# A change to a kernel

A Trainium2 kernel in raw Bass. Each change is traced through the code before it is run; then its result is given, and at the end why.

## The inputs

From the reference program:

~~~python
kernel_name = 'mk_gps_d2_gnn_r8_1a3e74'
~~~

The reference program's inputs, by name, type and shape:

~~~text
x: float32 [6250, 256]
src: int32 [200000]
dst: int32 [200000]
edge_weight: float32 [200000]
L0_gnn_Wq: float32 [256, 25]
L0_gnn_bq: float32 [25]
L0_gnn_Wk: float32 [256, 25]
L0_gnn_bk: float32 [25]
L0_mix_Wqkv: float32 [768, 256]
L0_mix_ln1_g: float32 [256]
L0_mix_ln1_b: float32 [256]
L0_mix_W1: float32 [256, 256]
L0_mix_b1: float32 [256]
L0_mix_W2: float32 [256, 256]
L0_mix_b2: float32 [256]
L0_mix_ln2_g: float32 [256]
L0_mix_ln2_b: float32 [256]
L0_ffn_attention_mask: float32 [8, 1, 1, 512]
L0_ffn_wr: float32 [256, 1]
L0_ffn_br: float32 [1]
L0_ffn_w1: float32 [256, 1024]
L0_ffn_b1: float32 [1024]
L0_ffn_w2: float32 [1024, 256]
L0_ffn_b2: float32 [256]
L1_gnn_W: float32 [256, 256]
L1_gnn_b: float32 [256]
L1_mix_Wq: float32 [256, 256]
L1_mix_Wk: float32 [256, 256]
L1_mix_Wv: float32 [256, 256]
L1_mix_Wm: float32 [256, 256]
L1_mix_W1: float32 [512, 512]
L1_mix_W2: float32 [512, 256]
L1_mix_g1: float32 [256]
L1_mix_b1: float32 [256]
L1_mix_g2: float32 [256]
L1_mix_b2: float32 [256]
L1_ffn_Wr: float32 [256, 8]
L1_ffn_br: float32 [8]
L1_ffn_W1: float32 [8, 256, 512]
L1_ffn_b1: float32 [8, 512]
L1_ffn_W2: float32 [8, 512, 256]
L1_ffn_b2: float32 [8, 256]
L1_ffn_gamma: float32 [256]
L1_ffn_beta: float32 [256]
~~~

## The kernel

This version passes the check below. Parts that the changes do not touch are left out, as marked.

~~~python
import concourse.bass as bass
from concourse import mybir
from contextlib import ExitStack
import numpy as np
F32 = mybir.dt.float32
I32 = mybir.dt.int32
BF16 = mybir.dt.bfloat16
U16 = mybir.dt.uint16
ALU = mybir.AluOpType
ACT = mybir.ActivationFunctionType
AX = mybir.AxisListType
P = 128
N, D, E = 6250, 256, 200000
KF = D // P
B = 125
NB = N // B
CH = 2
NC = NB // CH
TOK = CH * B
SUB = 4
G = P * SUB
NG = -(-E // G)
EP = NG * G
EC = EP // P
NS = NG + NB - 1
RING = 8
LAG = 4
AHEAD = 6
RW = 3
SMALL = 25
HEADS, HD = 8, 32
# ... lines 32 to 34 left out
SLOT = 17
# ... lines 36 to 40 left out
R, R_DVE = 5, 3
class Steps:
    def __init__(self, eng, sem):
        self.eng, self.sem, self.base, self.n = eng, sem, 0, 0
# ... lines 45 to 48 left out
    def mark(self, ins):
        ins.then_inc(self.sem, 1)
        self.n += 1
    def all(self):
        self.eng.wait_ge(self.sem, self.base + self.n)
def settle(pool, cell, settled, before):
    pool.wait_ge(settled, before)
    pool.tensor_tensor(cell, cell, cell, ALU.add).then_inc(settled, 1)
class loop:
    def __init__(self, eng, times, steps=None, per=0):
        self.eng, self.times, self.steps, self.per = eng, times, steps, per
# ... lines 60 to 73 left out
def gps_kernel(nc, A, out):
    ctx = ExitStack()
    phase_sems = []
    def sem(name):
        held = nc.semaphore(name)
        phase_sems.append((held, held.__enter__()))
        return phase_sems[-1][1]
    def pool_dma_sem(name):
        return ctx.enter_context(nc.semaphore(name))
    def end_phase():
        with nc.Block() as block:
            @block.sync
            def _(sp):
                for _, s in phase_sems:
                    sp.sem_clear(s)
        while phase_sems:
            phase_sems.pop()[0].__exit__(None, None, None)
    def sb(c, name, shape, dt=F32):
        return c.enter_context(nc.sbuf_tensor(name, shape, dt))
    def pb(c, name, shape=(P, 512), dt=F32):
        return c.enter_context(nc.psum_tensor(name, list(shape), dt))
    def one(ap):
        return ap.rearrange("p a n -> p (a n)")
# ... lines 97 to 99 left out
    table1 = nc.dram_tensor("table1", [N, D], F32).ap()
    spill_rec = [nc.dram_tensor(f"spill_rec{i}", [P, EC, RW], F32).ap() for i in range(2)]
    spill_pos = [nc.dram_tensor(f"spill_pos{i}", [P, EC], I32).ap() for i in range(2)]
    rec_d = [nc.dram_tensor(f"records{i}", [EP, RW], F32).ap() for i in range(2)]
    with ctx:
# ... lines 105 to 107 left out
        iota_n = sb(ctx, "iota_n", [P, B])
# ... lines 109 to 111 left out
        cell = sb(ctx, "cell", [1, 1], I32)
# ... lines 113 to 116 left out
        step_blk = [sb(ctx, f"step_blk{i}", [1, NS], I32) for i in range(2)]
        step_grp = [sb(ctx, f"step_grp{i}", [1, NS], I32) for i in range(2)]
        first_step = [sb(ctx, f"first_step{i}", [1, NG + 1], I32) for i in range(2)]
        step_node = [sb(ctx, f"step_node{i}", [P, NS]) for i in range(2)]
        X = sb(ctx, "X", [B, NB, D])
        room = sb(ctx, "room", [P, NB, D])
        U = room[0:B, :, :]
# ... lines 124 to 132 left out
        WIDE = 442
        pos = piece(EC)
        posi = piece(EC, I32)
        scratch = scratch_of(piece, WIDE)
        blkf = piece(EC, BF16)
# ... lines 138 to 140 left out
        def own_room(p, n, after=False):
# ... lines 142 to 226 left out
                loaded = [sem(f"head_loaded_{n}") for n in ("dst", "src", "wgt")]
# ... lines 228 to 385 left out
                    def _(sp):
                        with sp.If(sp.value_load(fallen[0:1, 0:1], min_val=0, max_val=EP) > 0):
                            sp.wait_ge(pos_done, -(-EC // WIDE))
                            sp.dma_start(spill_pos[0], blki[:, :]).then_inc(stored, 16)
                            sp.wait_ge(stored, 16)
                            mv.sp(sp)
                    @block.gpsimd
                    def _(pool):
                        with pool.If(pool.value_load(fallen[0:1, 0:1], min_val=0, max_val=EP) > 0):
                            mv.pool(pool)
# ... lines 396 to 473 left out
            def solve(self, dve, st):
                st(dve.tensor_scalar(self.var[:, :], self.mv[:, :, 1], LN_EPS, None, ALU.add))
                st(dve.tensor_scalar(self.half[:, :], self.var[:, :].bitcast(I32), 1, None, ALU.logical_shift_right))
                st(dve.tensor_scalar(self.guess[:, :], self.half[:, :], -1.0, float(0x5f3759df), ALU.mult, ALU.add))
                for _ in range(3):
                    st(dve.scalar_tensor_tensor(self.sq[:, :], self.r, -0.5, self.r, ALU.mult, ALU.mult))
                    st(dve.tensor_tensor(self.sq[:, :], self.sq[:, :], self.var[:, :], ALU.mult))
                    st(dve.scalar_tensor_tensor(self.r, self.sq[:, :], 1.5, self.r, ALU.add, ALU.mult))
# ... lines 482 to 493 left out
        def chunk_of(tile, k):
            return tile[0:B, k * CH:(k + 1) * CH, :]
# ... lines 496 to 534 left out
        def first_layer(edge, turns, batches):
            with ExitStack() as c:
# ... lines 537 to 570 left out
                with nc.Block() as block:
                    @block.sync
                    def _(sp):
                        done = 0
                        for i, (first, n, before) in enumerate(batches):
                            take = min(turns, before) - done
                            mv.sp(sp, done, take)
                            done += take
                            sp.wait_ge(spilled[i], 16)
                        if done < turns:
                            mv.sp(sp, done, turns - done)
                    @block.gpsimd
                    def _(pool):
                        mv.pool(pool)
# ... lines 585 to 760 left out
                    def _(dve):
# ... lines 762 to 814 left out
                        for t in range(NC + 3):
# ... lines 816 to 843 left out
                            if t < NC:
                                dve.wait_ge(m_mm, t + 1)
                                dve.wait_ge(x1_done, t)
                                messages(dve, st, u, z, psM).then_inc(u_done, 1)
                                dve.wait_ge(u_done, t + 1)
# ... lines 849 to 852 left out
                        dve.tensor_copy(nshift[:, :], ones[0:B, 0:CH]).then_inc(ended, 1)
                        dve.wait_ge(ended, 1)
                        dve.tensor_copy(U[:, 0:NB // 2, :], XN[0:B, 0:NB // 2, :])
        def second_layer(edge_l, turns, batches):
            BITS = 16
            with ExitStack() as c:
                free = [0]
                def room_of(p, n, dt=F32):
                    w = n // 2 if dt in (BF16, U16) else n
# ... lines 862 to 878 stand in the diff
                bits, cand = sb(c, "b_bits", [B, 3], I32), sb(c, "b_cand", [B, 3], I32)
                z = sb(c, "b_z", [B, CH, HEADS])
                norm, norm_o = Rsqrt(c, "b_norm", CH), Rsqrt(c, "b_norm_o", CH)
                nshift = sb(c, "b_nshift", [B, CH])
                wide = max(n for _, n, _ in batches)
                first_col = batches[0][0]
                H0 = free[0]
# ... lines 886 to 896 stand in the diff
                    nonlocal early
                    early += n
                    assert early <= H0 + 4000
# ... lines 900 to 902 left out
                v_sb = over_h(B, 2 * CH * KF * (P + 1)).rearrange("p (r g d) -> p r g d", r=2, g=CH * KF)
# ... lines 904 to 910 stand in the diff
                    return words[0:p, late - n:late]
                xR = words[:, H0:H0 + 4 * KF * TOK].rearrange("p (r f t) -> p r f t", r=4, f=KF)
                e2_sb = words[:, H0 + 2000:H0 + 2000 + KF * TOK]
                qT = words[:, H0 + 2500:H0 + 2500 + KF * TOK].rearrange("p (f t) -> p f t", f=KF)
                u = words[0:B, H0 + 3000:H0 + 3000 + CH * D].rearrange("p (b d) -> p b d", b=CH)
                uT = over_pos(P, KF * TOK).rearrange("p (f t) -> p f t", f=KF)
# ... lines 917 to 928 stand in the diff
                    sem("b_" + x) for x in ("turned", "xT", "h_mm", "h", "y_mm", "fin", "norm_x", "xn", "pos_own", "positions", "stored"))
                k_mm, v_mm, w_mm, a_mm, low, e_done, v_done, k_done, w_out, rows_free, setup, fold_mm = (
                    sem("b_" + x) for x in ("k_mm", "v_mm", "w_mm", "a_mm", "low", "e", "v", "k", "w_out", "rows_free", "setup", "fold_mm"))
                w_stored = [sem(f"b_w_stored{i}") for i in range(2)]
# ... lines 933 to 947 stand in the diff
                        done = 0
                        for i, (first, n, before) in enumerate(batches):
                            take = min(turns, before) - done
                            mv.sp(sp, done, take)
                            done += take
                            sp.wait_ge(pos_done, i + 1)
# ... lines 954 to 962 stand in the diff
# ... lines 963 to 978 left out
                        for k in range(NC):
# ... lines 980 to 988 left out
# ... lines 989 to 995 stand in the diff
                                last = pe.matmul(ps[:, 256 + i:257 + i], wm1[:, KF + j, i * P:(i + 1) * P], oF[:, j:j + 1], start=(j == 0), stop=(j == KF - 1))
# ... lines 997 to 1005 left out
                        for k in range(NC):
                            pe.wait_ge(xT_done, NC + k + 1)
                            for ps_, w_, lo, held, n in ((psK, wkv, 0, k_done, k_mm), (psV, wkv, D, v_done, v_mm), (psW, wp, 0, w_out, w_mm)):
                                pe.wait_ge(held, k)
# ... lines 1010 to 1017 left out
# ... lines 1018 to 1023 stand in the diff
                        for t in range(NC + 2):
# ... lines 1025 to 1032 left out
                            if t >= 2:
                                pe.wait_ge(m_done, t - 1)
# ... lines 1035 to 1038 left out
                            if 1 <= t <= NC:
                                pe.wait_ge(u_done, t)
                                if t >= 2:
                                    pe.wait_ge(mT_done, t - 1)
# ... lines 1043 to 1063 stand in the diff
                                                         kvd[:, f, :], start=True, stop=True)
                                last.then_inc(m_mm, 1)
                            if t + 1 < NC:
# ... lines 1067 to 1081 stand in the diff
                                pe.wait_ge(fin2, k)
                                for b in range(CH):
                                    for f in range(4):
# ... lines 1085 to 1098 stand in the diff
                        for r in range(R_DVE, NB, R):
# ... lines 1100 to 1191 left out
                    def _(dve):
# ... lines 1193 to 1195 left out
                        for r in range(NB + 1):
                            at = st.n
# ... lines 1198 to 1248 left out
                        dve.tensor_scalar(eq[:, :], w[:, :], thr[:, 0:1], None, ALU.is_equal).then_inc(eq_done, 1)
# ... lines 1250 to 1257 left out
                        st(dve.tensor_tensor(cum[:, :], cum[:, :], tot[:, :], ALU.subtract))
                        st(dve.tensor_tensor(cum[:, :], cum[:, :], ps[0:B, 64:64 + NB], ALU.add))
# ... lines 1260 to 1266 stand in the diff
                        st.mark(dve.tensor_tensor(offset[:, :], offset[:, :], gcn_b[:, :], ALU.add))
                        st.all()
                        dve.tensor_copy(nshift[:, :], ones[0:B, 0:CH]).then_inc(sel_done, 1)
                        dve.wait_ge(sel_done, 1)
                        steps = Steps(dve, pos_own)
# ... lines 1272 to 1275 left out
                        at = 0
# ... lines 1277 to 1284 left out
                        for k in range(NC):
# ... lines 1286 to 1297 left out
                            dve.scalar_tensor_tensor(nshift[:, :], norm.mv[:, :, 0], -1.0, norm.r, ALU.mult, ALU.mult).then_inc(norm_x, 1)
                            scans((k + 1) * 7 // 3 if k < 11 else 2 * NC // 2 + k - 10)
# ... lines 1300 to 1305 stand in the diff
                        st.all()
# ... lines 1307 to 1318 left out
                        for i in range(2):
# ... lines 1320 to 1338 stand in the diff
                                norm_o.solve(dve, st)
# ... lines 1340 to 1344 left out
                                dve.wait_ge(fin2, s + 1)
# ... lines 1346 to 1363 stand in the diff
                mean, half, var, rstd, shift = (sb(c, f"{name}_{x}", [B, NB]) for x in ("mean", "half", "var", "rstd", "shift"))
                own, var_done, sd_done, shift_done = (sem(name + x) for x in ("_own", "_var", "_sd", "_shift"))
                with nc.Block() as block:
                    @block.scalar
                    def _(act):
                        act.wait_ge(var_done, 1)
                        act.activation(rstd[:, :], var[:, :], ACT.Sqrt, bias=eps[0:B, 0:1]).then_inc(sd_done, 1)
                        act.wait_ge(shift_done, 1)
                        with loop(act, NB // R) as t:
                            for i in range(R_DVE, R):
                                r = bass.ds(t * R + i, 1)
                                act.activation(one(dst[0:B, r, :]), one(src[0:B, r, :]), ACT.Identity, bias=shift[:, r], scale=rstd[:, r])
# ... lines 1376 to 1390 left out
        class RowNorm:
# ... lines 1392 to 1415 left out
            def mean(self, b):
                return self.mv[:, b, 0:1]
            def rstd(self, b):
                return self.guess[:, b:b + 1].bitcast(F32)
        def transposed(c, name, srcs):
# ... lines 1421 to 1429 left out
            def turn(pe, k):
                pe.wait_ge(staged, k * n_src + n_src)
                for i in range(n_src):
                    for f in range(KF):
                        for b in range(CH):
                            at = (f * CH + b) * B
# ... lines 1436 to 1547 left out
            arrived, used, settled = (sem(f"{name}_{x}") for x in ("arrived", "used", "settled"))
            def each_group(eng, body):
                for s in range(RING):
                    body(0, s)
                with loop(eng, T - 1) as u:
                    for s in range(RING):
                        body(u + 1, s)
                for s in range(NG - T * RING):
                    body(T, s)
# ... lines 1557 to 1560 left out
                def arrive(t, s):
                    sp.wait_ge(got[s], t * (16 * SUB) + 16 * SUB)
                    sp.sem_inc(arrived, 1)
                def body(t, s):
                    load_records(sp, t * RING + s, rec_g[:, s, :, :], group_ready[s])
                    if near(t, s, -LAG):
                        arrive(*near(t, s, -LAG))
# ... lines 1568 to 1581 left out
            def group_of(eng, x):
                return eng.value_load(step_grp[which][0:1, bass.ds(x, 1)], min_val=0, max_val=NG - 1)
            def step_records(act, t, s):
                g = group_of(act, step(t, s))
                act.wait_ge(rec_free[s], t)
                load_records(act, g, rec_t[:, s, :, :], rec_ready[s])
            def slot_of(g):
                return bass.ds(g % RING, 1)
            return rows_t, rec_ready, arrived, used, sp_part, pool_part, group_of, step_records, slot_of
        def each_step(eng, steps, per, body):
            T = NS // RING
            for s in range(RING):
                body(0, s)
            with loop(eng, T - 2, steps, per) as u:
                for s in range(RING):
                    body(u + 1, s)
            for s in range(RING):
                body(T - 1, s)
        def step(t, s):
            return t * RING + s
        def near(t, s, n):
            if isinstance(t, int) and not 0 <= t * RING + s + n < NS:
                return None
            return t + (s + n) // RING, (s + n) % RING
        def begins(t, s, n=1):
            return isinstance(t, int) and t * RING + s < n
        def edge_softmax(edge):
# ... lines 1609 to 1611 left out
            with ExitStack() as c:
                rec_t = sb(c, name + "_rec", [P, RING, SUB, RW])
                lf = sb(c, name + "_lf", [P, RING, SUB])
                lk = sb(c, name + "_lk", [P, RING, SUB], BF16)
# ... lines 1616 to 1623 left out
                pE = sb(c, name + "_pE", [P, 2, SUB * B])
# ... lines 1625 to 1638 left out
                with nc.Block() as block:
                    @block.sync
                    def _(sp):
                        sp_part(sp)
                    @block.gpsimd
                    def _(pool):
                        pool_part(pool)
# ... lines 1646 to 1666 left out
                        def weights(t, s):
                            x, d = step(t, s), s % 2
                            pe.wait_ge(e_done, x + 1)
                            pe.wait_ge(p_done, x)
                            for j in range(SUB):
                                last = pe.transpose(psP[:, j * B:(j + 1) * B], pT[:, d, j * P:(j + 1) * P], ident[0:B, 0:B])
                            last.then_inc(p_turned, 1)
# ... lines 1674 to 1683 left out
                        def body(t, s):
                            if near(t, s, 1):
                                scores(*near(t, s, 1))
                            if near(t, s, 2):
                                turn(*near(t, s, 2))
                            if near(t, s, -1):
                                sums(*near(t, s, -1))
                            weights(t, s)
# ... lines 1692 to 1736 left out
                    def _(dve):
# ... lines 1738 to 1763 left out
                        def add(t, s):
                            d = s % 2
                            b = dve.value_load(step_blk[0][0:1, bass.ds(step(t, s), 1)], min_val=0, max_val=NB - 1)
                            lb, ub = l[:, bass.ds(b, 1)], one(U[:, bass.ds(b, 1), :])
# ... lines 1768 to 1777 left out
                        def body(t, s):
# ... lines 1779 to 1790 left out
                        masks(0, 1)
# ... lines 1792 to 1859 stand in the diff
            cap = float(-(-N * 125 // (n_e * 100)))
            with ExitStack() as c:
                wr = sb(c, name + "_wr", [P, KF, n_e])
                br = sb(c, name + "_br", [1, n_e])
                colsum = sb(c, name + "_colsum", [B, D])
                mT = sb(c, name + "_mT", [P, KF])
# ... lines 1866 to 1868 left out
                loaded, own, col_done, mean_mm, mT_done, lg_mm, to_exp, exp_done, w_done, w_mm = (
                    sem(f"{name}_{x}") for x in ("loaded", "own", "col", "mean_mm", "mT", "lg_mm", "to_exp", "exp", "w", "w_mm"))
                with nc.Block() as block:
                    @block.sync
                    def _(sp):
                        sp.dma_start(wr[:, :, :], A["L1_ffn_Wr"]).then_inc(loaded, 16)
                        sp.dma_start(br[:, :], A["L1_ffn_br"]).then_inc(loaded, 16)
# ... lines 1876 to 1889 left out
                    def _(act):
                        for i in range(3):
                            act.wait_ge(to_exp, i + 1)
                            k = n_e if i < 2 else 2
                            act.activation(ex[:, 0:k], lg[:, 0:k], ACT.Exp).then_inc(exp_done, 1)
# ... lines 1895 to 1925 left out
        XN = sb(ctx, "XN", [P, NB, D])
        def blk(k, b):
            return bass.ds(k * CH + b, 1)
        def scaled(dve, st, norm, dst, src_of, gain, offset, freed=None):
# ... lines 1930 to 1941 left out
        with ExitStack() as c0:
# ... lines 1943 to 1946 left out
            end_phase()
        left = EC // (2 * SLOT) - HEAD_TURNS - FIRST_TURNS
# ... lines 1949 to 1956 stand in the diff
        topw = sb(ctx, "topw", [B, 2])
# ... lines 1958 to 1960 left out
        held = {}
# ... lines 1962 to 1970 left out
        def mixed(dve, st, k, ys, b2, tmp, fin, norm, held):
            st(dve.scalar_tensor_tensor(tmp[:, :, :], ys[0], topw[:, 0:1], XN[0:B, bass.ds(k * CH, CH), :], ALU.mult, ALU.add))
            dve.scalar_tensor_tensor(tmp[:, :, :], ys[1], topw[:, 1:2], tmp[:, :, :], ALU.mult, ALU.add).then_inc(fin, 1)
# ... lines 1974 to 1990 left out
def lay_out(inputs):
# ... lines 1992 to 2002 left out
    wq, wk = a["L0_gnn_Wq"], a["L0_gnn_Wk"]
# ... lines 2004 to 2033 left out
    A = {n: nc.dram_tensor("in_" + n, v.shape, mybir.dt.from_np(v.dtype), kind="ExternalInput").ap() for n, v in arrays.items()}
# ... lines 2035 to 2038 left out
~~~

## The check

Each version is built for the chip and then run in the instruction-level simulator with its race detector on. The run must end, and the outputs must be finite and agree with the reference within bounds. A version can fail by a data race, a semaphore race, a deadlock, NaN or inf, wrong values, a read of memory that it has not written, or a refusal by the build. The simulator fills memory that was never written with NaN and refuses most reads of bytes that still belong to an earlier tile. The race detector takes semaphore waits and drains, with what follows from them, as order. Queue order serves between TensorE's matmuls and transposes, except in the row-tile case below; on another engine it does not order a compute instruction's write after an earlier compute instruction's read, whatever the distance. It also counts as data races, when nothing orders them, two engines on one PSUM bank and 32-partition quadrant, reads included; two matmuls from different row tiles of one tiling mode into one bank and quadrant; and two Pool instructions in which different Q7 cores both read or both write the same 16 partitions, the cores being counted from each operand's start partition. A wait on an engine's compute instruction covers its earlier compute instructions. Most reads of SBUF or PSUM bytes last written under another tensor's name are refused, padding included.

## Change 1, to the kernel above

~~~diff
--- before.py
+++ after.py
@@ -862,17 +862,35 @@
                     free[0] += w
                     part = words[0:p, free[0] - w:free[0]]
                     return part if dt == F32 else part.bitcast(dt)
-                wf1, wf2 = sb(c, "b_wf1", [P, KF, 4 * D]), sb(c, "b_wf2", [P, 8, D])
-                wr, wkv, wp, wm, wm2 = (sb(c, "b_" + n, s) for n, s in (
-                    ("wr", [B, D]), ("wkv", [P, KF, 2 * D]), ("wp", [P, KF, D]), ("wm", [P, KF, D]), ("wm2", [P, 4, D])))
-                wq = room_of(P, KF * D).rearrange("p (f d) -> p f d", f=KF)
+                ring = sb(c, "b_ring", [P, RING, SUB, D])
+                ring_words = ring[:, :, :, :].rearrange("p r s d -> p (r s d)")
+                ring_used = [0]
+                def ring_of(n, dt=F32):
+                    w = n // 2 if dt in (BF16, U16) else n
+                    ring_used[0] += w
+                    assert ring_used[0] <= RING * SUB * D
+                    part = ring_words[:, ring_used[0] - w:ring_used[0]]
+                    return part if dt == F32 else part.bitcast(dt)
+                wf1 = ring_of(KF * 4 * D).rearrange("p (f d) -> p f d", f=KF)
+                wf2 = ring_of(8 * D).rearrange("p (f d) -> p f d", f=8)
+                wkv = ring_of(KF * 2 * D).rearrange("p (f d) -> p f d", f=KF)
+                wr = sb(c, "b_wr", [B, D])
+                wq, wp, wm = (room_of(P, KF * D).rearrange("p (f d) -> p f d", f=KF) for _ in range(3))
                 wm1 = room_of(P, 4 * 2 * D).rearrange("p (j f) -> p j f", j=4)
+                wm2 = room_of(P, 4 * D).rearrange("p (f d) -> p f d", f=4)
+                tmp = room_of(B, CH * D).rearrange("p (b d) -> p b d", b=CH)
                 bf1, bf2, br = sb(c, "b_bf1", [P, 8]), sb(c, "b_bf2", [B, D]), sb(c, "b_br", [B, 1])
                 gF, oF, bias1 = sb(c, "b_gF", [P, KF]), sb(c, "b_oF", [P, KF]), sb(c, "b_bias1", [P, 4])
                 gain, offset, gcn_b = (sb(c, "b_" + n, [B, D]) for n in ("gain", "offset", "gcn_b"))
                 kvd = sb(c, "b_kvd", [P, KF, P + HH])
                 selw, w, v, eq, gt, tot, cum = (sb(c, "b_" + n, [B, NB]) for n in ("selw", "w", "v", "eq", "gt", "tot", "cum"))
-                stats, (mean, half, var, rstd, shift) = sb(c, "b_stats", [B, NB, 6]), (sb(c, "b_" + n, [B, NB]) for n in ("mean", "half", "var", "rstd", "shift"))
+                over_posi = ring_used[0]
+                def stat_of(n):
+                    nonlocal over_posi
+                    over_posi += n
+                    return ring_words[0:B, over_posi - n:over_posi]
+                stats = stat_of(NB * 6).rearrange("p (b n) -> p b n", n=6)
+                mean, half, var, rstd, shift = (stat_of(NB) for _ in range(5))
                 pos1, sign, kk, thr, n_ge = (sb(c, "b_" + n, [B, 1]) for n in ("pos1", "sign", "kk", "thr", "n_ge"))
                 cnt, ge3 = sb(c, "b_cnt", [B, 3]), sb(c, "b_ge3", [B, 3])
                 T, add = sb(c, "b_T", [B, 1], I32), sb(c, "b_add", [B, 1], I32)
@@ -886,11 +904,11 @@
                 hT = room_of(P, 2 * 8 * TOK).rearrange("p (r f t) -> p r f t", r=2, f=8)
                 flat_h = hT.rearrange("p r f t -> p (r f t)")
                 node, blki = flat_h[:, 0:EC].bitcast(I32), flat_h[:, EC:2 * EC].bitcast(I32)
-                pos, posi = room_of(P, EC - first_col), room_of(P, EC - first_col, I32)
-                scratch = (room_of(P, 2 * wide).rearrange("p (a n) -> p a n", a=2), room_of(P, 2 * wide, U16).rearrange("p (a n) -> p a n", a=2),
-                           room_of(P, wide + wide % 2, BF16))
-                blkf = room_of(P, EC, BF16)
-                tmp = room_of(B, CH * D).rearrange("p (b d) -> p b d", b=CH)
+                assert over_posi - ring_used[0] <= EC - first_col
+                pos, posi = room_of(P, EC - first_col), ring_of(EC - first_col, I32)
+                scratch = (ring_of(2 * wide).rearrange("p (a n) -> p a n", a=2), ring_of(2 * wide, U16).rearrange("p (a n) -> p a n", a=2),
+                           ring_of(wide + wide % 2, BF16))
+                blkf = ring_of(EC, BF16)
                 xT = room_of(P, KF * TOK).rearrange("p (f t) -> p f t", f=KF)
                 early = H0
                 def over_h(p, n):
@@ -904,7 +922,7 @@
                 prod = over_h(B, 2 * CH * D).rearrange("p (r b d) -> p r b d", r=2, b=CH)
                 assert free[0] <= NB * D
                 junk = scratch[0].rearrange("p a n -> p (a n)")[0:B, 0:2 * D].rearrange("p (a d) -> p a d", a=2)
-                late = H0 + 4000
+                late = H0 + 3000 + CH * D
                 def over_pos(p, n):
                     nonlocal late
                     late += n
@@ -917,12 +935,17 @@
                 mrow = over_pos(B, CH * D).rearrange("p (b d) -> p b d", b=CH)
                 mT = over_pos(P, KF * TOK).rearrange("p (f t) -> p f t", f=KF)
                 rT = over_pos(P, 4 * TOK).rearrange("p (f t) -> p f t", f=4)
+                pE = over_pos(P, 2 * SUB * B).rearrange("p (r s n) -> p r s n", r=2, s=SUB)
+                late = max(late, free[0])
+                rec_g = over_pos(P, RING * SUB * RW).rearrange("p (r s w) -> p r s w", r=RING, s=SUB)
+                lk = over_pos(P, 2 * SUB).rearrange("p (r s) -> p r s", r=2)
+                assert late <= NB * D
                 bank = [pb(c, f"b_bank{i}") for i in range(8)]
                 psT = bank[0]
                 psH, psY = bank[1:3], bank[3]
                 ps = bank[4]
                 psK, psV, psW, psA = bank[5], bank[6], bank[7], bank[4]
-                psQ, psM, psG, psR, psO = bank[1], bank[2:4], bank[6], [bank[7], bank[5]], bank[4]
+                psQ, psM, psG, psR, psO, psE = bank[1], bank[2:4], bank[2], [bank[4], bank[3]], bank[5], bank[6:8]
                 loaded, loaded2, freed, own, var_done, sd_done, shift_done, normed, cnt_done, sum_done, eq_done, rank_done, sel_done = (
                     sem("b_" + x) for x in ("loaded", "loaded2", "freed", "own", "var", "sd", "shift", "normed", "cnt", "sum", "eq", "rank", "sel"))
                 turned, xT_done, h_mm, h_done, y_mm, fin, norm_x, xn_done, pos_own, pos_done, stored = (
@@ -933,15 +956,35 @@
                 q_mm, m_mm, low2, e2, q_done, u_done, turned2, uT_done, g_mm, norm_f, m_done, turned3, mT_done, r_mm, r_done, o_mm, fin2, own2 = (
                     sem("b_" + x) for x in ("q_mm", "m_mm", "low2", "e2", "q", "u", "turned2", "uT", "g_mm", "norm_f", "m", "turned3", "mT", "r_mm", "r",
                                             "o_mm", "fin2", "own2"))
+                node_in, in_place = sem("b_node_in"), sem("b_in_place")
+                records = [sem(f"b_records{s}") for s in range(RING)]
+                got = [pool_dma_sem(f"b_got{s}") for s in range(RING)]
+                arrived, weighed, used, added, settled, step_own = (sem("b_" + x) for x in ("arrived", "weighed", "used", "added", "settled_g", "step_own"))
+                rec_v = rec_d[1].rearrange("(g p s) w -> g p (s w)", p=P, s=SUB)
                 small = ((wr, A["L0_ffn_wr"].partition_broadcast(B)), (br, A["L0_ffn_br"].partition_broadcast(B)),
                          (bf2, A["L0_ffn_b2"].partition_broadcast(B)), (gain, A["L1_mix_g2"].partition_broadcast(B)),
                          (offset, A["L1_mix_b2"].partition_broadcast(B)), (gcn_b, A["L1_gnn_b"].partition_broadcast(B)),
                          (wf1, A["L0_ffn_w1"]), (bf1, A["L0_ffn_b1"]), (wf2, A["L0_ffn_w2"]), (gF, A["L1_mix_g1T"]), (oF, A["L1_mix_b1T"]),
-                         (wkv, A["L1_mix_Wkv"]), (wp, A["L1_gnn_W"]), (wm, A["L1_mix_Wm"]), (wm2, A["L1_mix_W2"]))
+                         (wkv, A["L1_mix_Wkv"]))
+                held = ((wm1, A["L1_mix_W1"]), (wp, A["L1_gnn_W"]), (wq, A["L1_mix_Wq"]), (wm, A["L1_mix_Wm"]), (wm2, A["L1_mix_W2"]))
+                n_held = 16 * len(held)
                 n_loads = 16 * len(small)
                 mv = Turns("b", turns)
                 def flat(tile):
                     return tile.rearrange("p f t -> p (f t)")
+                T_G, BURST = NG // RING, 2
+                early_steps = 4 * BURST * (NC + 2)
+                assert (NS - early_steps) % BURST == 0
+                def group_of(eng, x):
+                    return eng.value_load(step_grp[1][0:1, bass.ds(x, 1)], min_val=0, max_val=NG - 1)
+                def each_group(eng, body):
+                    for s in range(RING):
+                        body(0, s)
+                    with loop(eng, T_G - 1) as u:
+                        for s in range(RING):
+                            body(u + 1, s)
+                    for s in range(NG - T_G * RING):
+                        body(T_G, s)
                 with nc.Block() as block:
                     @block.sync
                     def _(sp):
@@ -954,9 +997,35 @@
                             sp.dma_start(spill_pos[1][:, first:first + n], posi[:, first - first_col:first - first_col + n]).then_inc(stored, 16)
                             sp.wait_ge(stored, 16 * i + 16)
                         mv.sp(sp, done, turns - done)
+                        def arrive(t, s):
+                            sp.wait_ge(got[s], t * (16 * SUB) + 16 * SUB)
+                            sp.sem_inc(arrived, 1)
+                        def body(t, s):
+                            if not (isinstance(t, int) and t == 0):
+                                n = sp.value_load(first_step[1][0:1, bass.ds((t - 1) * RING + s + 1, 1)], min_val=1, max_val=NS)
+                                sp.wait_ge(used, n)
+                            sp.dma_start(rec_g[:, s, :, :].rearrange("p s w -> p (s w)"),
+                                         rec_v[bass.ds(t * RING + s, 1), :, :].rearrange("g p w -> (g p) w")).then_inc(records[s], 16)
+                            if near(t, s, -LAG):
+                                arrive(*near(t, s, -LAG))
+                        sp.wait_ge(in_place, 1)
+                        each_group(sp, body)
+                        for g in range(NG - LAG, NG):
+                            arrive(g // RING, g % RING)
                     @block.gpsimd
                     def _(pool):
                         mv.pool(pool)
+                        pool.wait_ge(mv.settled, 2 * turns)
+                        pool.tensor_tensor(cell[0:1, 0:1], cell[0:1, 0:1], cell[0:1, 0:1], ALU.add).then_inc(in_place, 1)
+                        pool.wait_ge(in_place, 1)
+                        pool.wait_ge(rows_free, 1)
+                        def body(t, s):
+                            pool.wait_ge(records[s], t * 16 + 16)
+                            settle(pool, cell[0:1, 0:1], settled, t * RING + s)
+                            for j in range(SUB):
+                                pool.indirect_dma_start(out=ring[:, s, j, :], out_offset=None, in_=table1,
+                                                        in_offset=bass.IndirectOffsetOnAxis(ap=rec_g[:, s, j, 1:2].bitcast(I32), axis=0)).then_inc(got[s], 16)
+                        each_group(pool, body)
                     @block.tensor
                     def _(pe):
                         for i in range(BITS + 2):
@@ -989,7 +1058,7 @@
                             if k:
                                 second(k - 1)
                         second(NC - 1)
-                        pe.wait_ge(loaded2, 48)
+                        pe.wait_ge(loaded2, n_held)
                         pe.wait_ge(sel_done, 1)
                         for i in range(4):
                             for j in range(KF):
@@ -1018,6 +1087,22 @@
                             if k:
                                 sums(k - 1)
                         sums(NC - 1)
+                        def edge_sum(x, d):
+                            g = group_of(pe, x)
+                            pe.wait_ge(weighed, x + 1)
+                            if not (isinstance(x, int) and x < 2):
+                                pe.wait_ge(added, x - 1)
+                            for j in range(SUB):
+                                last = pe.matmul(psE[d][0:B, 0:D], pE[:, d, j, :],
+                                                 ring[:, bass.ds(g % RING, 1), j, :].rearrange("p a w -> p (a w)"),
+                                                 start=(j == 0), stop=(j == SUB - 1))
+                            last.then_inc(used, 1)
+                        summed = 0
+                        def burst():
+                            nonlocal summed
+                            for d in range(BURST):
+                                edge_sum(summed + d, d)
+                            summed += BURST
                         pe.wait_ge(rows_free, 1)
                         pe.wait_ge(xT_done, 2 * NC)
                         turn_rows(pe, psT, xn_rows, 0).then_inc(turned, 1)
@@ -1043,21 +1128,27 @@
                                 else:
                                     pe.wait_ge(xT_done, 2 * NC + 2)
                                 turn_rows(pe, psT, lambda k, b: u[:, b, :], t).then_inc(turned2, 1)
-                            if t >= 2:
-                                k = t - 2
-                                pe.wait_ge(mT_done, k + 1)
-                                for i in range(4):
-                                    if k and i % 2 == 0:
-                                        pe.wait_ge(r_done, 2 * k + i // 2 - 1)
-                                    at = (i % 2) * TOK
-                                    for j in range(4):
-                                        x = xR[:, k % 4, j, :] if j < KF else mT[:, j - KF, :]
-                                        last = pe.matmul(psR[i // 2][:, at:at + TOK], wm1[:, j, i * P:(i + 1) * P], x, start=(j == 0), stop=(j == 3))
-                                    if i % 2:
-                                        last.then_inc(r_mm, 1)
+                            for pair in range(2):
+                                if t >= 2:
+                                    k = t - 2
+                                    pe.wait_ge(mT_done, k + 1)
+                                    if k:
+                                        pe.wait_ge(r_done, 2 * k + pair - 1)
+                                    if pair:
+                                        pe.wait_ge(u_done, min(t, NC))
+                                    for i in range(2 * pair, 2 * pair + 2):
+                                        at = (i % 2) * TOK
+                                        for j in range(4):
+                                            x = xR[:, k % 4, j, :] if j < KF else mT[:, j - KF, :]
+                                            last = pe.matmul(psR[pair][:, at:at + TOK], wm1[:, j, i * P:(i + 1) * P], x, start=(j == 0), stop=(j == 3))
+                                    last.then_inc(r_mm, 1)
+                                burst()
                             if t < NC:
                                 pe.wait_ge(q_done, t + 1)
                                 pe.wait_ge(u_done, t)
+                                if t >= 2:
+                                    pe.wait_ge(m_done, t - 1)
+                                    pe.wait_ge(r_done, 2 * (t - 2) + 2)
                                 for b in range(CH):
                                     for f in range(KF):
                                         last = pe.matmul(psM[b][0:B, f * (P + HH):(f + 1) * (P + HH)], qT[:, f, b * B:(b + 1) * B],
@@ -1067,15 +1158,19 @@
                                 if t:
                                     pe.wait_ge(uT_done, t)
                                 turn_rows(pe, psT, xn_rows, t + 1).then_inc(turned, 1)
+                            burst()
                             if 1 <= t <= NC:
                                 k = t - 1
                                 pe.wait_ge(uT_done, t)
                                 pe.wait_ge(m_done, k)
+                                if t < NC:
+                                    pe.wait_ge(u_done, t + 1)
                                 for b in range(CH):
                                     for f in range(KF):
                                         last = pe.matmul(psG[0:B, b * D:(b + 1) * D], uT[:, f, b * B:(b + 1) * B], wm[:, f, :],
                                                          start=(f == 0), stop=(f == KF - 1))
                                 last.then_inc(g_mm, 1)
+                            burst()
                             if t >= 2:
                                 k = t - 2
                                 pe.wait_ge(r_done, 2 * k + 2)
@@ -1085,14 +1180,18 @@
                                         last = pe.matmul(psO[0:B, b * D:(b + 1) * D], rT[:, f, b * B:(b + 1) * B], wm2[:, f, :],
                                                          start=(f == 0), stop=(f == 3))
                                 last.then_inc(o_mm, 1)
+                        assert summed == early_steps
+                        with loop(pe, (NS - early_steps) // BURST) as t:
+                            for d in range(BURST):
+                                edge_sum(t * BURST + (early_steps + d), d)
                     @block.scalar
                     def _(act):
                         for dst, src in small:
                             act.dma_start(dst[tuple(slice(None) for _ in dst.shape)], src).then_inc(loaded, 16)
                         act.wait_ge(freed, 1)
-                        act.dma_start(node, A["src"]).then_inc(loaded2, 16)
-                        act.dma_start(wm1, A["L1_mix_W1"]).then_inc(loaded2, 16)
-                        act.dma_start(wq, A["L1_mix_Wq"]).then_inc(loaded2, 16)
+                        act.dma_start(node, A["src"]).then_inc(node_in, 16)
+                        for dst, src in held:
+                            act.dma_start(dst, src).then_inc(loaded2, 16)
                         act.wait_ge(var_done, 1)
                         act.activation(rstd[:, :], var[:, :], ACT.Sqrt, bias=eps[0:B, 0:1]).then_inc(sd_done, 1)
                         act.wait_ge(shift_done, 1)
@@ -1260,7 +1359,7 @@
                         st(dve.scalar_tensor_tensor(cum[:, :], cum[:, :], kk[:, 0:1], eq[:, :], ALU.is_lt, ALU.mult))
                         st(dve.tensor_tensor(gt[:, :], gt[:, :], cum[:, :], ALU.add))
                         st(dve.tensor_tensor(selw[:, :], gt[:, :], w[:, :], ALU.mult))
-                        dve.wait_ge(loaded2, 48)
+                        dve.wait_ge(node_in, 16)
                         st(dve.tensor_scalar(blki, node, -float(B // 2), 1.0 / B, ALU.add, ALU.mult))
                         st.mark(dve.tensor_copy(blkf, blki))
                         st.mark(dve.memset(scratch[2], 1.0))
@@ -1300,6 +1399,7 @@
                         dve.wait_ge(h_done, 8 * NC)
                         st.mark(dve.memset(v_sb[:, :, :, P:P + 1], 1.0))
                         dve.wait_ge(fold_mm, 1)
+                        dve.wait_ge(loaded2, n_held)
                         st.mark(dve.tensor_copy(bias1[:, :], ps[:, 256:260]))
                         for j in range(KF):
                             st.mark(dve.tensor_scalar(wm1[:, KF + j, :], wm1[:, KF + j, :], gF[:, j:j + 1], None, ALU.mult))
@@ -1320,19 +1420,42 @@
                             dve.wait_ge(w_stored[i], 16 * ((NC + 1 - i) // 2))
                         dve.wait_ge(xn_done, NC)
                         dve.tensor_copy(nshift[:, :], ones[0:B, 0:CH]).then_inc(rows_free, 1)
-                        st = Steps(dve, own2)
+                        st, steps = Steps(dve, own2), Steps(dve, step_own)
+                        def weights(x, d):
+                            g = group_of(dve, x)
+                            rec = rec_g[:, bass.ds(g % RING, 1), :, :].rearrange("p a s w -> p (a s) w")
+                            dve.wait_ge(arrived, g + 1)
+                            if not (isinstance(x, int) and x < 2):
+                                dve.wait_ge(used, x - 1)
+                            steps(dve.tensor_scalar(lk[:, d, :], rec[:, :, 0], step_node[1][:, bass.ds(x, 1)], None, ALU.subtract))
+                            for j in range(SUB):
+                                last = dve.tensor_scalar(pE[:, d, j, :], iota_n[:, :], lk[:, d, j:j + 1], rec[:, j, 2:3], ALU.is_equal, ALU.mult)
+                            last.then_inc(weighed, 1)
+                        def add_sum(x, d):
+                            b = dve.value_load(step_blk[1][0:1, bass.ds(x, 1)], min_val=0, max_val=NB - 1)
+                            ub = one(X[:, bass.ds(b, 1), :])
+                            dve.wait_ge(used, x + 1)
+                            if not (isinstance(x, int) and x < 1):
+                                dve.wait_ge(added, x)
+                            dve.tensor_tensor(ub, ub, psE[d][0:B, 0:D], ALU.add).then_inc(added, 1)
+                        summed = 0
+                        def burst():
+                            nonlocal summed
+                            for d in range(BURST):
+                                add_sum(summed + d, d)
+                            summed += BURST
+                            for d in range(BURST):
+                                weights(summed + d, d)
+                        for d in range(BURST):
+                            weights(d, d)
                         for t in range(NC + 3):
-                            s, f = t - 3, t - 2
-                            if f >= 1:
-                                dve.wait_ge(m_done, min(f, NC))
-                            if 0 <= f < NC:
-                                norm.solve(dve, st)
-                                dve.scalar_tensor_tensor(nshift[:, :], norm.mv[:, :, 0], -1.0, norm.r, ALU.mult, ALU.mult).then_inc(norm_f, 1)
-                                dve.wait_ge(norm_f, f + 1)
+                            s = t - 3
                             if t < NC:
                                 dve.wait_ge(e2, t + 1)
                                 dve.wait_ge(m_mm, t)
                                 dve.scalar_tensor_tensor(flat(qT), psQ[:, 0:KF * TOK], 0.0, e2_sb, ALU.max, ALU.add).then_inc(q_done, 1)
+                            if t < NC + 2:
+                                burst()
                             if s >= 0:
                                 dve.wait_ge(o_mm, s + 1)
                                 norm_o.moments(dve, st, 0, both_halves(psO))
@@ -1346,18 +1469,38 @@
                                 st.all()
                                 for b in range(CH):
                                     st.mark(dve.scalar_tensor_tensor(tmp[:, b, :], tmp[:, b, :], norm_o.rstd(b), offset[:, :], ALU.mult, ALU.add))
+                                dve.wait_ge(added, summed)
                                 st(dve.tensor_tensor(chunk_of(X, s), chunk_of(X, s), chunk_of(XN, s), ALU.add))
-                                st.mark(dve.tensor_tensor(chunk_of(X, s), chunk_of(X, s), tmp[:, :, :], ALU.add))
+                                st(dve.tensor_tensor(chunk_of(X, s), chunk_of(X, s), tmp[:, :, :], ALU.add))
+                            if t < NC + 2:
+                                burst()
                             if t < NC:
                                 dve.wait_ge(m_mm, t + 1)
                                 dve.wait_ge(turned2, t)
                                 messages(dve, st, u, z, psM).then_inc(u_done, 1)
                                 dve.wait_ge(u_done, t + 1)
                                 st.all()
-                            if 0 <= t - 1 < NC:
+                            if t < NC + 2:
+                                burst()
+                            if 1 <= t <= NC:
+                                k = t - 1
                                 dve.wait_ge(g_mm, t)
                                 norm.moments(dve, st, 0, both_halves(psG))
+                                if k:
+                                    dve.wait_ge(m_done, k)
+                                norm.solve(dve, st)
+                                dve.scalar_tensor_tensor(nshift[:, :], norm.mv[:, :, 0], -1.0, norm.r, ALU.mult, ALU.mult).then_inc(norm_f, 1)
+                                dve.wait_ge(norm_f, k + 1)
+                            if t < NC + 2:
+                                burst()
                         st.all()
+                        assert summed == early_steps
+                        with loop(dve, (NS - early_steps) // BURST - 1, steps, BURST) as t:
+                            for d in range(BURST):
+                                add_sum(t * BURST + (early_steps + d), d)
+                                weights(t * BURST + (early_steps + BURST + d), d)
+                        for d in range(BURST):
+                            add_sum(NS - BURST + d, d)
         def layer_norm(name, src, dst):
             with ExitStack() as c:
                 stats = sb(c, name + "_stats", [B, NB, 6])
@@ -1792,68 +1935,6 @@
                         maxima(0, 0)
                         each_step(dve, st, RING * 9, body)
                         add(NS // RING - 1, RING - 1)
-        def edge_sums():
-            name = "gcn"
-            with ExitStack() as c:
-                rec_t = sb(c, name + "_rec", [P, RING, SUB, RW])
-                lk = sb(c, name + "_lk", [P, 2, SUB])
-                pE = sb(c, name + "_pE", [P, 2, SUB, B])
-                psE = [pb(c, f"{name}_psE{i}") for i in range(2)]
-                rec_free = [sem(f"{name}_rec_free{s}") for s in range(RING)]
-                rows_t, rec_ready, arrived, used, sp_part, pool_part, group_of, step_records, slot_of = edge_walk(
-                    name, 1, table1, D, rec_t, rec_free)
-                own = sem(name + "_own")
-                added = [sem(f"{name}_added{i}") for i in range(2)]
-                with nc.Block() as block:
-                    @block.sync
-                    def _(sp):
-                        sp_part(sp)
-                    @block.gpsimd
-                    def _(pool):
-                        pool_part(pool)
-                    @block.scalar
-                    def _(act):
-                        with loop(act, NS // RING) as t:
-                            for s in range(RING):
-                                step_records(act, t, s)
-                    @block.tensor
-                    def _(pe):
-                        with loop(pe, NS // RING) as t:
-                            for s in range(RING):
-                                d = s % 2
-                                g = group_of(pe, t * RING + s)
-                                pe.wait_ge(arrived, g + 1)
-                                pe.wait_ge(rec_free[s], t + 1)
-                                pe.wait_ge(added[d], t * (RING // 2) + s // 2)
-                                for j in range(SUB):
-                                    last = pe.matmul(psE[d][0:B, 0:D], pE[:, d, j, :],
-                                                     rows_t[:, slot_of(g), j, :].rearrange("p a w -> p (a w)"),
-                                                     start=(j == 0), stop=(j == SUB - 1))
-                                last.then_inc(used, 1)
-                    @block.vector
-                    def _(dve):
-                        st = Steps(dve, own)
-                        def weights(t, s):
-                            x, d = t * RING + s, s % 2
-                            dve.wait_ge(rec_ready[s], t * 16 + 16)
-                            if near(t, s, -2):
-                                dve.wait_ge(used, x - 1)
-                            st(dve.tensor_scalar(lk[:, d, :], rec_t[:, s, :, 0], step_node[1][:, bass.ds(x, 1)], None, ALU.subtract))
-                            for j in range(SUB):
-                                last = dve.tensor_scalar(pE[:, d, j, :], iota_n[:, :], lk[:, d, j:j + 1], rec_t[:, s, j, 2:3],
-                                                         ALU.is_equal, ALU.mult)
-                            last.then_inc(rec_free[s], 1)
-                        def body(t, s):
-                            d = s % 2
-                            if near(t, s, 1):
-                                weights(*near(t, s, 1))
-                            b = dve.value_load(step_blk[1][0:1, bass.ds(t * RING + s, 1)], min_val=0, max_val=NB - 1)
-                            ub = one(X[:, bass.ds(b, 1), :])
-                            dve.wait_ge(used, t * RING + s + 1)
-                            dve.wait_ge(added[1 - d], t * (RING // 2) + (s + 1) // 2)
-                            dve.tensor_tensor(ub, ub, psE[d][0:B, 0:D], ALU.add).then_inc(added[d], 1)
-                        weights(0, 0)
-                        each_step(dve, st, RING, body)
         def route_experts(topi, topw):
             name = "route"
             n_e = 8
@@ -1949,8 +2030,6 @@
         second_layer(edge["l"], left, [(first, n, first // (2 * SLOT) - HEAD_TURNS - FIRST_TURNS) for first, n in ((918, 238), (1156, 408))])
         end_phase()
         assert moved[0] == EC, moved
-        edge_sums()
-        end_phase()
         layer_norm("ln_h", X, XN)
         end_phase()
         topi = sb(ctx, "topi", [1, 8], mybir.dt.uint32)
~~~

### Trace

1. The hunks, in order.
 - Allocation: `ring` [P,8,4,256] is new. wf1, wf2, wkv, posi, scratch and blkf move into it. wp, wm and wm2 move into `room`, and the stats sit over posi.
 - `late` drops to H0+3512, and pE, rec_g and lk are added behind rT.
 - Banks: psG becomes 2, psR [4,3], psO 5, psE 6 and 7.
 - Semaphores: node_in, in_place, records, got, arrived, weighed, used, added, settled and step_own are new. loaded2 now counts 80.
 - SP and Pool gain the group walk, PE gains `edge_sum` bursts, ACT loads `held`, and DVE gains `weights`/`add_sum` bursts and an earlier norm_f.
 - `edge_sums` is removed.

2. Constants: NG=391, EC=1564, NS=391+50-1=440, NC=25, TOK=250. `early_steps` = 4·2·27 = 216. The remainder of 224 is even, so 112 pairs are left.

3. Ring words: wf1 2048, wf2 4096, wkv 5120, posi (1564-918=646) 5766, scratch 816+408+204 to 7194, blkf 782 to 7976. The limit is 8192. The stats take 300+250=550, under 646. Both asserts hold.

4. Room words: wq, wp, wm 1536, wm1 3584, wm2 4608, tmp 5120=H0. hT ends at 9120, pos at 9766, xT at 10266. Late starts at 8632: uT 9132, mrow 9644, mT 10144, rT 11144, pE 12144, rec_g 12240, lk 12248. The limit is 12800.

5. Does mT/rT over xT (9766..10266) hurt? The K/V/W pass waits on xT_done up to 2·NC, and the main loop's printed matmuls read xR. The mT write follows `turned3`, a PE instruction issued after all those matmuls. PE matmuls complete in program order, so it is ordered. uT now overlaps the over_h area, whose stored rows are covered by w_stored before rows_free.

6. Is `junk` (scratch[0], now ring words 5766 on) written while gathers fill the ring? Before the change scratch[0] lay at H0+5292..6108, and rT at H0+5512..6512. A main-loop junk write would already have overwritten rT. It is therefore an earlier-pass tile.

7. SBUF bytes: X, XN and room take 153600, ring 32768, eight step tables about 14080, five [.,256] tiles 5120, seven [B,NB] tiles 1400. That is 206968. kvd adds about 1 KiB, iota_n 500, and small tiles follow. Usable space is about 212992. Against the old version, growth is 32768 - 28672 - 2200 = about 1.9 KB. Hidden tiles (identity, Turns buffers) prevent a full total, so this stays a modest risk.

8. First ring overwrite: Pool waits `in_place` and `rows_free`. DVE signals rows_free after w_stored, which implies the last W matmul. K and V matmuls precede it on PE, so wkv reads are over, and the FFN weights earlier still. The posi spill is waited by SP before its remaining turns; the last batch's turn bound, from 1156//34=34, is below the total from 1564//34=46, so Pool's last turns follow it. The end of Turns is left out: whether its scatters are awaited, and whether mv.settled reaches exactly 2·turns, cannot be read.

9. Ring reuse: SP for group g≥8 waits `used >= first_step[g-7]`, so every step of g-8 is done. Its DVE reads precede weighed, and its gathers precede arrived. Pool's gather follows records[s]. The tail groups 384..390 arrive up to 386 in the body, then 387..390. At LAG 4 no cycle forms, because group g-7 needs only arrivals through g-7.

10. table1 and rec_d: table1 stores are covered by rows_free. Completion increments of full value are what the Trainium skill's DMA page requires, and got waits t·64+64 for four DMAs of 16.

11. Edge step x: weights wait used x-1 (step x-2 read pE[d]), and lk is followed by the step wait. PE waits weighed x+1 and added x-1, so psE[d] was read by add x-2. add_sum waits used x+1 and added x. For x=0, 1, 100 and 439 the counts match. X chunk updates wait added==summed, and both are now `st`, so later add_sums are ordered. The dynamic scalar pointer resembles `step_node[1][:, bass.ds(x,1)]`.

12. Bank 3: psR[1] writing at t waits u_done min(t,NC), so messages t-1 have read psM. psM(t) waits r_done 2(t-2)+2. Bank 2: psG(t-1) waits u_done t+1, and psM(t) waits m_done t-1, which follows the moments through norm_f. At t=NC the loop-top wait serves. Bank 4: psA was emptied before kvd and bias1 was copied. Banks 5, 6 and 7: PE's weighed wait inherits the w_stored chain, so psW is empty; the psK and psV evacuations feed PE's own sums. The Trainium skill's PSUM rule of ordering by bank × quadrant is met.

13. Do the bursts deadlock? PE burst n needs DVE burst n-1, and DVE burst n needs PE burst n. In iteration t, DVE's q precedes DB0. Its output stage needs o_mm t-2, from PE iteration t-1. DB1 precedes messages(t), which needs psM(t) after PE B1. DB2 needs B2, g_mm needs u_done t+1, and DB3 needs B3 after psG. PE's B0 at t+1 needs DB3 and m_done t, which ACT gives after the norm_f issued in iteration t. At t=27 DVE has no burst and waits o_mm 25, the last PE output. It closes.

14. Could ACT's order break it? psM(t) newly waits for r(t-2) before `turned` t+2 is issued. ACT's loop is left out. PE issues R before that transpose, so an ACT loop in the same order closes; the reverse order would hang.

15. Moved norm: `moments` writes mv early, but solve and nshift wait m_done k, so ACT has finished with r and nshift of k-1.

16. Weight reads: PE and DVE both wait loaded2 80 before wm1 and wp, and node waits node_in 16. `freed` precedes the held loads into room. Stats share bytes with posi under the same tensor name, and the selection lies between them.

17. Python scoping: `held` is a local tuple and the PE loop's own `held` is separate. The loop Steps advance 2 per trip, matching two weights calls.

18. No fault is found in the printed lines. The riskiest new access is psM(t) in bank 3 against ACT's read of psR[1], closed by `pe.wait_ge(r_done, 2 * (t - 2) + 2)`. The remaining risk is a hang through ACT's unseen order or mv.settled, then SBUF space. The forecast is a pass.

Verdict before the run: it passes the check (chance of passing: 73 in 100).

### Result

The version passed the check. It also gave the right result on a Trainium2 chip.

## Why change 1 passed

A near version failed with a data race:

~~~text
RaceCondition: Single-core race (core 0)
READ(cell) without proper synchronization with prior op WRITE(cell) which is Pool instruction #3617, but this READ is only synchronized with Pool instructions through #3599.
Prior Instruction I-13147 :  PL TensorTensor wait:S[b_settled]>=R[Pool_tmp_13144] out=[dt.int32@cell_set:[[1, 1], [1, 1]]] in=[dt.int32@cell_set:[[1, 1], [1, 1]], dt.int32@cell_set:[[1, 1], [1, 1]]] op=AluOpType.add  update:S[b_settled]++1
Current Instruction I-13203 :  PL TensorTensor wait:S[sent1]>=12512 out=[dt.int32@cell_set:[[1, 1], [1, 1]]] in=[dt.int32@cell_set:[[1, 1], [1, 1]], dt.int32@cell_set:[[1, 1], [1, 1]]] op=AluOpType.add  update:S[b_in_place]++1
~~~

From that version to this one:

~~~diff
--- before.py
+++ after.py
@@ -1016,4 +1016,5 @@
                     def _(pool):
                         mv.pool(pool)
+                        pool.wait_ge(mv.settled, 2 * turns)
                         pool.tensor_tensor(cell[0:1, 0:1], cell[0:1, 0:1], cell[0:1, 0:1], ALU.add).then_inc(in_place, 1)
                         pool.wait_ge(in_place, 1)
~~~

The near version broke at the handover on Pool from the turns to the new group walk. After `mv.pool(pool)`, the kernel adds `cell` to itself and raises `in_place`, on which SP's record loads wait. The turns' settling adds, such as I-13147, write the same `cell` and raise `b_settled`.

In the near version the add that raises `b_in_place`, I-13203, carried only `S[sent1]>=12512`. That covered Pool instructions through #3599, but the earlier write of `cell` that the message names was #3617. By the message, being later on Pool's queue did not order the read after that write.

The one line that differs, `pool.wait_ge(mv.settled, 2 * turns)`, waits for the last settling add's own completion. The add and the signal then follow it. The next line, `pool.wait_ge(in_place, 1)`, orders the first `settle` of the group walk after this add in turn. From there each `settle` waits for the count of its predecessors on `settled`, a separate semaphore named `b_settled_g`.

The deciding rule, that on Pool a read needs a completion wait or a drain after an earlier Pool write of the same bytes, comes from the message. The Trainium skill's GPSIMD page states the hazard for partitions that a different Q7 core wrote. `cell` is a single element on one partition, so chip harm from the near version is unlikely; not run.

The trace in hindsight. The forecast was right, but the near version's fault was not named. Step 8 came closest: it asked whether `mv.settled` "reaches exactly 2·turns" and left it open. It never said that the wait orders two accesses to `cell`, and step 18 put the greatest risk in PSUM bank 3 instead. The result settles that doubt, the unseen ACT order of step 14 and the SBUF space of step 7.

Step 7 is false in "eight step tables about 14080": six rows hold 440 words and the two `first_step` rows 392, so 13696 bytes, and the listed total is 206584, not 206968. The growth of 1896 bytes is right.

Steps 6, 8 and 14 rested partly on left-out lines. The ring, room, group-tail and burst counts recount correctly.

To carry over. When a change adds a Pool instruction on a cell that earlier Pool instructions write, check that it waits on the completion count of the last such write or of a later Pool compute instruction, or that a drain stands between; a wait on another semaphore may cover only earlier instructions.
